# A change to a kernel

A Trainium2 kernel in raw Bass. Each change is traced through the code before it is run; then its result is given, and at the end why.

## The inputs

From the reference program:

~~~python
kernel_name = 'mk_gnn_ffn_d4_gnn_r8_4c58d2'
~~~

The reference program's inputs, by name, type and shape:

~~~text
x: float32 [6250, 256]
src: int32 [100000]
dst: int32 [100000]
edge_attr_64: float32 [100000, 64]
node_vec1: float32 [6250, 1]
L0_gnn_ln_gamma: float32 [256]
L0_gnn_ln_beta: float32 [256]
L0_gnn_Wq: float32 [256, 256]
L0_gnn_bq: float32 [256]
L0_gnn_Wk: float32 [256, 256]
L0_gnn_bk: float32 [256]
L0_gnn_Wv: float32 [256, 256]
L0_gnn_bv: float32 [256]
L0_gnn_Wskip: float32 [256, 256]
L0_gnn_bskip: float32 [256]
L0_ffn_gamma: float32 [256]
L0_ffn_beta: float32 [256]
L0_ffn_Wr: float32 [256, 8]
L0_ffn_br: float32 [8]
L0_ffn_W1: float32 [8, 256, 512]
L0_ffn_b1: float32 [8, 512]
L0_ffn_W2: float32 [8, 512, 256]
L0_ffn_b2: float32 [8, 256]
L1_gnn_w0: float32 [256, 256]
L1_gnn_w1: float32 [256, 256]
L1_ffn_W_gat: float32 [256, 16]
L1_ffn_att_src: float32 [4, 4]
L1_ffn_att_dst: float32 [4, 4]
L1_ffn_b_gat: float32 [16]
L1_ffn_ln_gamma: float32 [16]
L1_ffn_ln_beta: float32 [16]
L1_ffn_W1: float32 [4, 256, 512]
L1_ffn_b1: float32 [4, 512]
L1_ffn_W2: float32 [4, 512, 256]
L1_ffn_b2: float32 [4, 256]
L1_ffn_edge_index: int32 [2, 131072]
L2_gnn_W_self: float32 [256, 256]
L2_gnn_W_func: float32 [256, 256]
L2_gnn_W_att: float32 [1, 576]
L2_ffn_router_w: float32 [8, 256]
L2_ffn_w1: float32 [8, 256, 256]
L2_ffn_b1: float32 [8, 256]
L2_ffn_w2: float32 [8, 256, 256]
L2_ffn_b2: float32 [8, 256]
L3_gnn_weight: float32 [256, 256]
L3_gnn_attn_l: float32 [4, 64]
L3_gnn_attn_r: float32 [4, 64]
L3_ffn_gate_w: float32 [256, 8]
L3_ffn_gate_b: float32 [8]
L3_ffn_w1: float32 [8, 256, 1024]
L3_ffn_b1: float32 [8, 1024]
L3_ffn_w2: float32 [8, 1024, 256]
L3_ffn_b2: float32 [8, 256]
~~~

## The kernel

This version passes the check below. Parts that the changes do not touch are left out, as marked.

~~~python
from contextlib import ExitStack
import concourse.bass as bass
from concourse import mybir
F32 = mybir.dt.float32
BF16 = mybir.dt.bfloat16
I32 = mybir.dt.int32
U32 = mybir.dt.uint32
ALU = mybir.AluOpType
ACT = mybir.ActivationFunctionType
AX = mybir.AxisListType
ds = bass.ds
P = 128
N = 6250
D = 256
DC = D // P
T = -(-N // P)
LAST = N - (T - 1) * P
Q = 4
EPS = 1e-5
GATHERED = 8
FAR = 1.0e30
class Phase:
    def __init__(self, nc, name):
        self.nc, self.name, self.ctx, self.sems = nc, name, ExitStack(), []
    def __enter__(self):
        return self
    def sb(self, name, shape, dt=F32):
        return self.ctx.enter_context(self.nc.sbuf_tensor(f"{self.name}_{name}", shape, dt))
    def ps(self, name, shape, dt=F32):
        return self.ctx.enter_context(self.nc.psum_tensor(f"{self.name}_{name}", shape, dt))
    def sem(self, name):
        s = self.ctx.enter_context(self.nc.semaphore(f"{self.name}_{name}"))
        self.sems.append(s)
        return s
    gathered = []
    def gathered_sem(self, slot):
        self.sems.append(self.gathered[slot])
        return self.gathered[slot]
# ... lines 39 to 50 left out
def steps(eng, n, stages, lead=4, tail=0, unroll=2, in_order=False):
# ... lines 52 to 70 left out
def wait_free(eng, sem, count, q, need=1):
    if not fixed(q) or count >= need:
        eng.wait_ge(sem, count)
def bc(ap, axis, shape):
    return ap.unsqueeze(axis).to_broadcast(shape)
# ... lines 76 to 79 left out
        made = ph.sem("made")
# ... lines 81 to 105 left out
        self.tiles = -(-(self.cols + T) // (2 * Q)) * 2 * Q
        self.quads = self.tiles // Q
# ... lines 108 to 112 left out
    def __init__(self, nc, ph, L, first, n, slots=(0, 1, 2, 3), unroll=4):
        used = [q for q in range(n) if q % unroll in slots]
        assert len(slots) <= 4 and first + len(used) <= L.quads and unroll in (2, 4)
        self.L, self.first, self.n, self.slots, self.unroll = L, first, n, slots, unroll
        self.uses = [len([q for q in used if q % unroll == s]) for s in slots]
        self.rec = ph.sb("moved", [P, len(slots), 5 * Q], I32)
        self.fetched = [ph.sem(f"fetched{k}") for k in range(len(slots))]
        self.stored = [ph.gathered_sem(4 + k) for k in range(len(slots))]
        self.taken = ph.sem("move_taken")
# ... lines 122 to 135 left out
        self.bound = pool.to_reg(P * self.L.tiles - 1)
# ... lines 137 to 149 left out
    def run(self, block, with_sp=True):
        if with_sp:
            @block.sync
            def _(sp):
                steps(sp, self.n, [(0, self.fetch(sp))], unroll=self.unroll)
                self.fetched_all(sp)
        @block.gpsimd
        def _(pool):
            self.start(pool)
            steps(pool, self.n, [(0, self.move(pool))], unroll=self.unroll)
class Carrier:
    def __init__(self, nc, ph, parts):
        self.parts, self.quads = parts, sum(n for _, _, n in parts)
        self.rec = ph.sb("carried", [P, self.quads, 5 * Q], I32)
        self.fetched = ph.sem("records_fetched")
        self.stored = [ph.gathered_sem(4 + k) for k in range(4)]
        self.taken = ph.sem("records_taken")
    def fetch(self, sp):
        at = 0
        for L, first, n in self.parts:
# ... lines 170 to 173 left out
    def landed(self, sp):
        for k in range(4):
            uses = len(range(k, self.quads, 4))
            if uses:
                sp.wait_ge(self.stored[k], 16 * Q * uses)
# ... lines 179 to 191 left out
    def run(self, block, with_sp=True):
        if with_sp:
            @block.sync
            def _(sp):
                self.fetch(sp)
                self.landed(sp)
        @block.gpsimd
        def _(pool):
            self.start(pool)
            self.move(pool, 0, self.quads)
class Unmoved:
    def __init__(self, lists):
        self.lists, self.next = lists, [0] * len(lists)
    def take(self, quads):
        parts = []
        for k, L in enumerate(self.lists):
# ... lines 208 to 213 left out
    def moved(self, L):
        return self.next[self.lists.index(L)] == L.columns
def make_edges(nc, ctx, L, extra=False):
    sb = lambda n, s, dt: ctx.enter_context(nc.sbuf_tensor(f"{L.name}_{n}", s, dt))
    L.src = sb("src", [P, L.tiles], I32)
    L.dst = sb("dst", [P, L.tiles], F32)
    L.extra = sb("extra", [P, L.tiles], F32) if extra else None
    L.block = sb("block", [1, L.tiles], I32)
# ... lines 222 to 224 left out
        loaded = ph.sem("loaded")
        with nc.Block() as block:
            @block.sync
            def _(sp):
                sp.dma_start(rec[:].rearrange("p t k -> p (t k)"),
                             L.dram.rearrange("(p t) k -> p (t k)", p=P)).then_inc(loaded, 16)
                sp.dma_start(L.block[:], L.block_d).then_inc(loaded, 16)
                sp.wait_ge(loaded, 32)
# ... lines 233 to 240 left out
def count_edges(nc, core, L, src_d, dst_d, attr_d=None, watt_d=None, beside=None, clear=None):
    C, K, TE = L.cols, L.chunk, L.tiles
    G = C // K
# ... lines 244 to 248 left out
    with Phase(nc, f"count_{L.name}") as ph:
        carrier = Carrier(nc, ph, beside) if beside else None
        cq = -(-C // Q)
        W = cq * Q
        src = ph.sb("src", [P, W], I32)
        dst = ph.sb("dst", [P, W], I32)
        di = ph.sb("di", [P, W], I32)
        buck = ph.sb("buck", [P, W])
        far = ph.sb("far", [P, W])
# ... lines 258 to 262 left out
        quads = lambda ap: ap.rearrange("p (c j) -> p c j", j=Q)
        FT = TE // 8
        fill = ph.sb("fill", [P, FT, 4], I32)
        NB = 4
        oh = ph.sb("oh", [P, NB, C], BF16)
        at = ph.sb("at", [P, NB, C])
        same = ph.sb("same", [P, 2, G, K])
        groups = ph.sb("groups", [P, T, G + 1])
        before = ph.sb("before", [P, T, G + 1])
        keep = ph.sb("keep", [P, T, G + 1])
        base = ph.sb("base", [P, T])
# ... lines 274 to 284 left out
        block_sb = ph.sb("block", [1, TE], I32)
# ... lines 286 to 308 left out
        with nc.Block() as block:
# ... lines 310 to 347 left out
            def _(dve):
# ... lines 349 to 411 left out
                for k in range(T):
                    if k >= NB:
                        dve.wait_ge(summed, k - NB + 1)
                    dve.scalar_tensor_tensor(out=by_group(at[:, k % NB, :]), in0=by_group(buck[:, 0:C]),
                                             scalar=float(k), in1=bc(before[:, k, 0:G], 2, [P, G, K]),
                                             op0=ALU.is_equal, op1=ALU.mult).then_inc(looked, 1)
# ... lines 418 to 448 left out
            def _(pe):
# ... lines 450 to 453 left out
                for k in range(T):
                    pe.wait_ge(looked, k + 1)
                    for h in range(2):
                        ins = pe.matmul(place[:, h, 0:C // 2], core.ident[:],
                                        at[:, k % NB, h * (C // 2):(h + 1) * (C // 2)],
# ... lines 459 to 466 left out
                ins.then_inc(blksum, 1)
            @block.gpsimd
            def _(pool):
                pool.iota(slot_i[:], pattern=[[1, TE]], base=0, channel_multiplier=0).then_inc(slots, 1)
                if attr_d is not None:
                    pool.wait_ge(attr_in, 16)
                    for q in range(NA):
                        par = q % AB
                        pool.wait_ge(att_sem[par], 16 * parts_in * (q // AB + 1))
                        pool.tensor_tensor(attr[:, par], attr[:, par], bc(w3[:], 1, [P, AC, 64]), ALU.mult
                                           ).then_inc(weighed, 1)
                if carrier:
# ... lines 479 to 493 stand in the diff
        self.mark(ins)
        self.eng.wait_ge(self.sem, self.first + self.k)
def copy_f(dve, out, in_):
    return dve.tensor_scalar(out, in_, 1.0, None, ALU.mult)
def rows_of(table, t, a=0, b=None):
    return table[ds(t * P, P), a:(table.shape[1] if b is None else b)]
def statistics(nc, core, inp, name, beside=None):
    with Phase(nc, name) as ph:
        st = ph.sb("st", [P, T, 6])
        half = ph.sb("half", [P, T])
        mean = ph.sb("mean", [P, T])
# ... lines 505 to 508 left out
        with nc.Block() as block:
# ... lines 510 to 538 left out
            def _(act):
                act.wait_ge(own2, 8)
                act.activation(sq[:], ve[:], ACT.Sqrt).then_inc(sq_ready, 1)
def normalize(nc, core, out, name, add=True, beside=None):
    with Phase(nc, name) as ph:
        z_ready = ph.sem("z_ready")
        carrier = Carrier(nc, ph, beside) if beside else None
        with nc.Block() as block:
# ... lines 547 to 549 left out
            def _(act):
                def scale(t, par):
                    act.activation(out[:, ds(t, 1), :].rearrange("p o d -> p (o d)"),
                                   core.x[:, ds(t, 1), :].rearrange("p o d -> p (o d)"), ACT.Identity,
                                   bias=core.nmean[:, ds(t, 1)], scale=core.rstd[:, ds(t, 1)]).then_inc(z_ready, 1)
                steps(act, T, [(0, scale)])
# ... lines 556 to 567 left out
        got, turned, copied = [ph.sem(n) for n in ("got", "turned", "copied")]
        pieces = []
        for k, (dst, w) in enumerate(parts):
# ... lines 571 to 574 left out
            def _(sp):
                for k, dst, w, r0, n in pieces:
                    sp.dma_start(raw[0:n, k, :], w[r0:r0 + n, :]).then_inc(got, 16)
# ... lines 578 to 596 left out
def project(nc, core, name, inp, nout, w_loads, w_sb=None, bias_loads=(), affine=None, add_to_x=False,
            stores=(), keep_z=None, to_sbuf=(), att=(), att_loads=(), beside=None):
    with Phase(nc, name) as ph:
        carrier = Carrier(nc, ph, beside) if beside else None
        W = w_sb if w_sb is not None else ph.sb("w", [P, DC, nout])
# ... lines 602 to 608 left out
        bias = ph.sb("bias", [P, nout]) if bias_loads else None
# ... lines 610 to 612 left out
        (loaded, z_raw, aff, z_ready, turned, zt_ready, out_done, evac, own_att, sbuf_done, xadd) = [
            ph.sem(n) for n in ("loaded", "z_raw", "affine", "z_ready", "turned", "zt_ready", "out_done", "evac",
                                "own_att", "sbuf_done", "xadd")]
        st = [ph.sem("stored0"), ph.sem("stored1")]
# ... lines 617 to 742 left out
G4 = 4
S8 = 8
def gather_quad(pool, table, ix, rows, sem, bound):
    for j in range(Q):
        pool.indirect_dma_start(rows[:, j, :], None, table, bass.IndirectOffsetOnAxis(ap=ix[:, j:j + 1], axis=0),
                                bounds_check=bound, oob_is_err=False).then_inc(sem, 16)
def blocks_of(nc, engine, L, q, tiles=Q):
    _, vals = nc.values_load_multi_w_load_instructions(L.block[0:1, ds(q * tiles, tiles)], engines=(engine,),
                                                       min_val=0, max_val=T - 1,
                                                       skip_runtime_bounds_check_because="made below T on chip")
    return vals
def edge_max(nc, core, L, name, heads, table, width, val, best, queries=None, extra=None, kept=None,
             beside=None, along=None, s_out=None):
    H, W, dot = heads, width, queries is not None
    R = table.shape[1] if along is not None else W
    with Phase(nc, name) as ph:
        ix = ph.sb("ix", [P, G4, Q], I32)
        rows = ph.sb("rows", [P, G4, Q, R])
        laid = [ph.sem(f"laid{k}") for k in range(G4)] if along is not None else None
        parts = ph.sb("parts", [P, 2, P], BF16)
        rem = ph.sb("rem", [P, 2, Q * H])
        far = ph.sb("far", [P, G4, Q, P], BF16)
        pt = ph.sb("pt", [P, 2, P], BF16)
        sel = ph.sb("sel", [P, Q * H, P], BF16)
        top = ph.sb("top", [P, Q, H])
        ptp = ph.ps("ptp", [P, P], BF16)
        mx = ph.ps("mx", [P, 4, 512])
# ... lines 770 to 774 left out
        got = [ph.gathered_sem(k) for k in range(G4)]
        s4 = ph.sb("s4", [P, S8, Q, P], BF16)
        s_stored = [ph.sem(f"s_stored{k}") for k in range(S8)] if s_out is not None else None
        minus_far = ph.sb("minus_far", [P, 1])
        if dot:
            st = ph.sb("st", [P, 2, Q, P])
            prod = ph.sb("prod", [P, Q, W])
            stp = ph.ps("stp", [P, Q, P], BF16)
# ... lines 783 to 788 left out
                def lay(q, slot):
                    sp.wait_ge(got[slot], (q - slot) * (16 * Q // G4) + 16 * Q)
                    sp.dma_start(along[:, ds(q * Q, Q), :], rows[:, slot, :, W:R]).then_inc(laid[slot], 16)
# ... lines 792 to 830 left out
                def index(q, slot):
                    wait_free(act, got[slot % G4], (q - slot % G4) * (16 * Q // G4), q)
                    act.copy(ix[:, slot % G4, :], L.src[:, ds(q * Q, Q)]).then_inc(ix_ready, 1)
                def copy_st(q, slot):
                    act.wait_ge(st_turned, q + 1)
                    wait_free(act, q_done, q - 1, q)
                    act.copy(st[:, slot % 2], stp[:]).then_inc(st_ready, 1)
                def copy_pt(q, slot):
                    act.wait_ge(pt_turned, q + 1)
                    wait_free(act, mx_done, (q - 1) * Q, q)
                    act.copy(pt[:, slot % 2, :], ptp[:]).then_inc(pt_ready, 1)
                def exclude(q, slot):
                    act.wait_ge(s_ready, q + 1)
                    wait_free(act, mx_done, (q - 3) * Q, q)
                    act.activation(far[:, slot % G4], s4[:, slot], ACT.Identity, bias=minus_far[:],
                                   scale=FAR).then_inc(far_ready, 1)
# ... lines 847 to 866 left out
                def turn_parts(q, slot):
                    pe.wait_ge(parts_own, (q + 1) * 5)
                    wait_free(pe, pt_ready, q, q)
                    pe.transpose(ptp[:], parts[:, slot % 2, :],
                                 core.ident_b[:]).then_inc(pt_turned, 1)
# ... lines 872 to 967 left out
def edge_sum(nc, core, L, name, acc, width, table=None, heads=0, val=None, ma=None, slope=None,
             scale=1.0, along=None, beside=None, fold=False):
    H, W = heads, width
    HA = H * (2 if slope is not None else 1)
    R = W + H
    with Phase(nc, name) as ph:
        ix = ph.sb("ix", [P, G4, Q], I32)
        assert not fold or (H == 1 and along is not None)
        rows = ph.sb("rows", [P, G4, Q, R if fold else W])
        s4 = ph.sb("s4", [P, G4 if H else S8, Q, P])
        one_set = ph.sem("one_set")
        o = ph.ps("o", [P, Q, 512])
        (ix_ready, taken, s_ready, out_done, acc_own, rows_used) = [ph.sem(n) for n in (
            "ix_ready", "taken", "s_ready", "out_done", "acc_own", "rows_used")]
# ... lines 982 to 989 left out
            st = ph.sb("st", [P, 2, Q, P], BF16)
            wr = ph.sb("weighted", [P, 2, Q, H if fold else R])
            me = ph.sb("me", [P, 2, Q, HA])
# ... lines 993 to 995 left out
            stp = ph.ps("stp", [P, 2, 2 * Q, P], BF16)
            mep = ph.ps("mep", [P, 2, 512])
# ... lines 998 to 1003 left out
        with nc.Block() as block:
# ... lines 1005 to 1036 left out
                def index(q, slot):
                    wait_free(act, got[slot % G4], (q - slot % G4) * (16 * Q // G4), q)
                    act.copy(ix[:, slot % G4, :], L.src[:, ds(q * Q, Q)]).then_inc(ix_ready, 1)
                def copy_st(q, slot):
                    act.wait_ge(st_turned, q + 1)
                    wait_free(act, me_done, q - 1, q)
                    act.copy(st[:, slot % 2], stp[:, slot % 2, 0:Q]).then_inc(st_ready, 1)
# ... lines 1044 to 1108 left out
            def _(dve):
                if H:
                    oe = Own(dve, e_own, e_per)
# ... lines 1112 to 1117 left out
                    hi, mid, lo = (ma_parts[:, :, k, :] for k in range(3))
# ... lines 1119 to 1123 left out
                    if fold:
                        dve.memset(rows[:, :, :, W:R], 1.0).then_inc(one_set, 1)
                def onehot(q, slot):
                    if H:
                        wait_free(dve, st_turned, q - 7, q)
                        wait_free(dve, wide_ready, q - 7, q)
                    else:
                        wait_free(dve, out_done, (q - 7) * Q, q)
                    dve.tensor_tensor((s4b if H else s4)[:, slot], bc(core.row[:], 1, [P, Q, P]),
                                      bc(L.dst[:, ds(q * Q, Q)], 2, [P, Q, P]), ALU.is_equal).then_inc(s_ready, 1)
                def exponent(q, slot):
                    if slope is None:
                        yield
                    dve.wait_ge(me_done, q + 1)
                    wait_free(dve, ex_ready, q - 1, q)
                    oe.at(q)
                    eb, mb, v = e[:, slot % 2], me[:, slot % 2], val[:, ds(q * Q, Q), :]
# ... lines 1141 to 1143 left out
                    oe.wait()
                    if slope is None:
                        oe.mark(dve.tensor_tensor(eb, v, mb, ALU.subtract))
                    else:
                        oe.mark(dve.tensor_tensor(eb, v, mb[:, :, H:], ALU.add))
                        yield
                        oe.wait()
# ... lines 1151 to 1153 left out
                        oe.wait()
                        oe.mark(dve.tensor_tensor(eb, eb, mb[:, :, 0:H], ALU.subtract))
                def weigh(q, slot):
                    yield
                    dve.wait_ge(ex_ready, q + 1)
                    dve.wait_ge(got[slot % G4], (q - slot % G4) * (per_quad // G4) + per_quad)
                    src = rows[:, slot % G4]
                    r = wr[:, slot % 2]
                    c = W // H
                    by_head = lambda ap: ap.rearrange("p q (h c) -> p q h c", h=H)
                    dve.tensor_tensor(by_head(r[:, :, 0:W]), by_head(src), bc(r[:, :, W:R], 3, [P, Q, H, c]),
                                      ALU.mult).then_inc(rows_used, 1)
                def add(q, slot):
                    b = blocks_of(nc, mybir.EngineType.DVE, L, q)
                    for j in range(Q):
                        dve.wait_ge(out_done, q * Q + (j + 1))
                        wait_free(dve, acc_own, q * Q + j, q)
                        a = acc[:, ds(b[j], 1), :]
                        dve.tensor_tensor(a, a, o[:, j, 0:R].unsqueeze(1), ALU.add).then_inc(acc_own, 1)
                        yield
                if H:
                    steps(dve, n, [(0, onehot), (2, exponent)] + [(4, weigh)] * (not fold)
# ... lines 1176 to 1181 stand in the diff
        tb = ph.sb("tb", [P, 2, table.shape[1]]) if table is not None else None
        v = ph.sb("v", [P, 2, D])
        den = ph.sb("den", [P, T, 2 * heads]) if heads else None
        has = ph.sb("has", [P, T, 2]) if select else None
        got = [ph.sem("got0"), ph.sem("got1")]
        own, pre = ph.sem("own"), ph.sem("pre")
        per = 1 + 2 * (heads > 0) + 2 * select
        carrier = Carrier(nc, ph, beside) if beside else None
        with nc.Block() as block:
            if carrier:
                carrier.run(block, with_sp=table is None)
            if table is not None:
                @block.sync
                def _(sp):
                    if carrier:
                        carrier.fetch(sp)
                    def load(t, par):
                        wait_free(sp, own, (t - 1) * per, t)
                        sp.dma_start(tb[:, par, :], rows_of(table, t)).then_inc(got[par], 16)
                    steps(sp, T, [(0, load)])
# ... lines 1202 to 1204 left out
            def _(dve):
# ... lines 1206 to 1214 left out
                def tile(t, par):
# ... lines 1216 to 1218 left out
                    if heads:
                        c = W // heads
                        wait_free(dve, own, t * per - per, t)
# ... lines 1222 to 1224 left out
                        dve.wait_ge(got[par], (t - par) * 8 + 16)
                        own_part = tb[:, par, D:2 * D] if select else tb[:, par, 0:D]
# ... lines 1227 to 1235 left out
class Core:
    def __init__(self, nc, ctx):
        sb = lambda n, s, dt=F32: ctx.enter_context(nc.sbuf_tensor(n, s, dt))
# ... lines 1239 to 1242 left out
        self.row = sb("row", [P, P])
        self.part = sb("part", [P, 1])
        self.ident_b = sb("ident_b", [P, P], BF16)
        self.ident4_b = sb("ident4_b", [P, 4, P], BF16)
        Phase.gathered = [ctx.enter_context(nc.semaphore(f"gathered{k}")) for k in range(GATHERED)]
# ... lines 1248 to 1251 left out
        zeroed, got = ph.sem("zeroed"), ph.sem("got")
        with nc.Block() as block:
            @block.vector
            def _(dve):
                dve.memset(core.x[:, T - 1, :], 0.0).then_inc(zeroed, 1)
            @block.sync
            def _(sp):
                sp.dma_start(core.x[:, 0:T - 1, :], x[0:(T - 1) * P, :].rearrange("(t p) d -> p t d", p=P)).then_inc(got, 16)
                sp.wait_ge(zeroed, 1)
                sp.dma_start(core.x[0:LAST, T - 1, :], x[(T - 1) * P:N, :]).then_inc(got, 16)
                sp.wait_ge(got, 32)
# ... lines 1263 to 1267 left out
            def _(sp):
                sp.dma_start(out[0:(T - 1) * P, :].rearrange("(t p) d -> p t d", p=P), core.x[:, 0:T - 1, :]).then_inc(stored, 16)
                sp.dma_start(out[(T - 1) * P:N, :], core.x[0:LAST, T - 1, :]).then_inc(stored, 16)
                sp.wait_ge(stored, 32)
def fill(nc, name, items):
    with Phase(nc, name) as ph:
        with nc.Block() as block:
            @block.vector
            def _(dve):
                for ap, v in items:
                    dve.memset(ap, v)
def layer0_gnn(nc, core, main, unmoved, w):
    pairs = nc.dram_tensor("pairs", [T * P, 2 * D], F32).ap()
    along = nc.dram_tensor("along", [P, main.tiles, D], F32).ap()
    skip = nc.dram_tensor("skip", [T * P, D], F32).ap()
    with ExitStack() as ctx:
        sb = lambda n, s, dt=F32: ctx.enter_context(nc.sbuf_tensor(n, s, dt))
        acc = sb("l0_acc", [P, T, D + 4])
# ... lines 1286 to 1299 left out
        best = sb("l0_best", [P, T, 4])
        score = sb("l0_score", [P, main.tiles, 4])
# ... lines 1302 to 1317 left out
        sb = lambda n, s, dt=F32: ctx.enter_context(nc.sbuf_tensor(f"{name}_{n}", s, dt))
# ... lines 1319 to 1322 left out
def route(nc, core, R, logits, mode, capacity=None, beside=None):
# ... lines 1324 to 1356 left out
                def _(sp):
                    carrier.fetch(sp)
                    carrier.landed(sp)
            @block.gpsimd
            def _(pool):
                pool.iota(run_i[:], pattern=[[1, runs]], base=0, channel_multiplier=0).then_inc(numbered, 1)
                if carrier:
                    carrier.start(pool)
                    carrier.move(pool, 0, carrier.quads)
# ... lines 1366 to 1374 left out
            def _(pe):
                pe.wait_ge(ranked, 1)
                pe.matmul(pre[:], core.tri[:], flat(both[:]), start=True, stop=True)
                pe.matmul(totp[:], core.ones[:], flat(both[:]), start=True, stop=True).then_inc(counted, 1)
# ... lines 1379 to 1465 left out
        rows = ph.sb("rows", [P, G4, D])
        ix = ph.sb("ix", [P, G4, K], I32)
        staged, taken = [ph.sem(n) for n in ("staged", "taken")]
# ... lines 1469 to 1471 left out
            def _(sp):
                for g in range(G4):
                    sp.wait_ge(put[g], 16 * K * len(range(g, T, G4)))
            @block.scalar
            def _(act):
                def stage(t, slot):
                    wait_free(act, put[slot], (t - slot) * (16 * K // G4), t)
                    act.copy(ix[:, slot, :], R.put[:, ds(t, 1), :].rearrange("p o k -> p (o k)"))
                    act.copy(rows[:, slot, :], z[:, ds(t, 1), :].rearrange("p o d -> p (o d)")).then_inc(staged, 1)
                steps(act, T, [(0, stage)], unroll=G4)
# ... lines 1482 to 1493 left out
def experts(nc, core, R, sorted_rows, results, w1, b1, w2, b2, act_fn, beside=None):
# ... lines 1495 to 1630 left out
            def _(act):
                def stage(t, slot):
                    wait_free(act, got[slot], (t - slot) * (16 * K // G4), t)
                    act.copy(ix[:, slot, :], R.take[:, ds(t, 1), :].rearrange("p o k -> p (o k)")).then_inc(staged, 1)
                steps(act, T, [(0, stage)], unroll=G4)
# ... lines 1636 to 1681 left out
def mixture(nc, core, name, logits, mode, k, z, w1, b1, w2, b2, act_fn, capacity=None, beside=(None, None)):
    with ExitStack() as ctx:
        R = Routing(nc, ctx, name, w1.shape[0], k)
# ... lines 1685 to 1720 left out
def layer3_ffn(nc, core, w):
    E = w["w1"].shape[0]
# ... lines 1723 to 1731 left out
def gat_self(nc, core, acc, ma, own_rows):
    H, C = 4, 4
# ... lines 1734 to 1752 left out
            def _(act):
                act.wait_ge(ready, 1)
                act.activation(flat(ex[:]), flat(ex[:]), ACT.Exp).then_inc(done, 1)
def gat_sum(nc, core, L, acc, kept, ma, s_in, slope):
    H, W = 4, 16
    HA, R, B = 2 * H, W + H, 8
# ... lines 1759 to 1780 left out
            def _(sp):
                def load(q, slot):
                    wait_free(sp, out_done, q - 7, q)
                    sp.dma_start(s8[:, slot], s_in[:, ds(q * B, B), :]).then_inc(s_loaded[slot], 16)
                steps(sp, n, [(0, load)], unroll=S8, lead=8)
# ... lines 1786 to 1813 left out
                def copy_st(q, slot):
                    act.wait_ge(st_turned, q + 1)
                    wait_free(act, me_done, q - 1, q)
                    act.copy(st[:, slot % 2], stp[:, slot % 2]).then_inc(st_ready, 1)
                def expo(q, slot):
                    act.wait_ge(e_own, (q + 1) * 4)
                    wait_free(act, parts_own, (q - 1) * 2, q)
                    act.activation(wr[:, slot % 2, :, W:R], e[:, slot % 2], ACT.Exp).then_inc(ex_ready, 1)
# ... lines 1822 to 1894 left out
def gat_scores(nc, core, acc, scores, w):
    H, C = 4, 4
# ... lines 1897 to 1909 left out
            def _(sp):
                for k, a in enumerate((w["b_gat"], w["ln_gamma"], w["ln_beta"])):
                    sp.dma_start(cst[:, k, :], a.rearrange("(o n) -> o n", o=1).to_broadcast([P, F])
                                 ).then_inc(loaded, 16)
# ... lines 1914 to 1945 left out
            def _(act):
                act.wait_ge(own, 13)
                act.activation(root[:], var[:], ACT.Sqrt).then_inc(rooted, 1)
def layer1_ffn(nc, core, gat, unmoved, w):
    HE = 16
    table = nc.dram_tensor("gat_table", [T * P, 4 + HE], F32).ap()
    onehots = nc.dram_tensor("gat_onehots", [P, gat.tiles, P], BF16).ap()
    with ExitStack() as ctx:
# ... lines 1954 to 1956 left out
        ma = sb("gat_ma", [P, T, 8])
        acc = sb("gat_acc", [P, T, HE + 4])
        own_rows = sb("gat_own", [P, T, 4 + HE])
        statistics(nc, core, core.x, "gat_stat", beside=unmoved.take(3))
        with nc.sbuf_tensor("gat_kept", [P, gat.tiles, 4 + HE], F32) as kept:
            project(nc, core, "gat_proj", core.x, HE, [(0, w["W_gat"])],
                    stores=[(table, "out", 0, HE, 4), (table, a_src, 0, 4, 0)],
                    to_sbuf=[(own_rows[:, :, 4:], 0)],
                    att=[(a_src, 0, 4, 4), (ma[:, :, 4:], 0, 4, 4)],
                    att_loads=[(0, w["att_src"].rearrange("(o h) e -> o (h e)", o=1)),
                               (1, w["att_dst"].rearrange("(o h) e -> o (h e)", o=1))],
                    beside=unmoved.take(gat.columns))
            assert unmoved.moved(gat)
            with ExitStack() as c4:
                make_edges(nc, c4, gat)
                load_edges(nc, gat)
                copy_all(nc, "gat_copy", [(ma[:, :, 0:4], a_src[:]), (own_rows[:, :, 0:4], a_src[:])])
                edge_max(nc, core, gat, "gat_max", 4, table, 4 + HE, kept[:, :, 0:4], ma[:, :, 0:4], kept=kept,
                         s_out=onehots)
                gat_self(nc, core, acc, ma, own_rows)
                gat_sum(nc, core, gat, acc, kept, ma, onehots, 0.2)
        gat_scores(nc, core, acc, scores, w)
        with nc.sbuf_tensor("gat_z", [P, T, D], F32) as z:
            normalize(nc, core, z, "gat_norm", add=False)
            mixture(nc, core, "m1", scores, "top", 2, z, w["W1"], w["b1"], w["W2"], w["b2"], ACT.Gelu)
def copy_all(nc, name, pairs):
    with Phase(nc, name) as ph:
        with nc.Block() as block:
            @block.vector
            def _(dve):
# ... lines 1987 to 2013 stand in the diff
    table = nc.dram_tensor("l3_table", [T * P, D + 4], F32).ap()
    left = nc.dram_tensor("l3_left", [T * P, 4], F32).ap()
    with ExitStack() as ctx:
        sb = lambda n, s, dt=F32: ctx.enter_context(nc.sbuf_tensor(n, s, dt))
        al = sb("l3_al", [P, T, H])
        ar = sb("l3_ar", [P, T, H])
        statistics(nc, core, core.x, "l3_stat")
        project(nc, core, "l3_proj", core.x, D, [(0, w["weight"])],
                stores=[(table, "out", 0, D, 0), (left, al, 0, H, 0), (table, ar, 0, H, D)],
                att=[(al, 0, H, C), (ar, 0, H, C)],
                att_loads=[(0, w["attn_l"].rearrange("(o h) e -> o (h e)", o=1)),
                           (1, w["attn_r"].rearrange("(o h) e -> o (h e)", o=1))])
        with Phase(nc, "l3_mix") as ph:
            idx = ph.sb("idx", [P, T, 2], I32)
            ix = ph.sb("ix", [P, G4, 2], I32)
            rows = ph.sb("rows", [P, G4, D + 4])
# ... lines 2030 to 2035 left out
            zeroed, listed, staged, taken, kept, own, ready, done, mix = [ph.sem(n) for n in (
                "zeroed", "listed", "staged", "taken", "kept", "own", "ready", "done", "mix")]
            got = [ph.gathered_sem(k) for k in range(G4)]
            with nc.Block() as block:
# ... lines 2040 to 2049 left out
                def _(act):
                    act.wait_ge(listed, 64)
                    def stage(t, slot):
                        wait_free(act, got[slot], (t - slot) * 8, t)
# ... lines 2054 to 2057 left out
                    act.activation(alpha[:].rearrange("p t h -> p (t h)"), alpha[:].rearrange("p t h -> p (t h)"),
                                   ACT.Exp).then_inc(done, 1)
                @block.gpsimd
                def _(pool):
                    bound = pool.to_reg(N - 1)
                    def gather(t, slot):
                        wait_free(pool, kept, t - 3, t)
                        pool.wait_ge(staged, t + 1)
                        pool.sem_inc(taken, 1)
                        pool.indirect_dma_start(rows[:, slot, :], None, table,
                                                bass.IndirectOffsetOnAxis(ap=ix[:, slot, 0:1], axis=0),
                                                bounds_check=bound, oob_is_err=False).then_inc(got[slot], 16)
                        pool.indirect_dma_start(lrow[:, slot, :], None, left,
                                                bass.IndirectOffsetOnAxis(ap=ix[:, slot, 1:2], axis=0),
                                                bounds_check=bound, oob_is_err=False).then_inc(got[slot], 16)
# ... lines 2073 to 2107 left out
def gnn_stack_kernel(nc, a, out):
    w = [{k[len(p):]: v for k, v in a.items() if k.startswith(p)} for p in LAYERS]
    E = a["src"].shape[0]
# ... lines 2111 to 2156 left out
~~~

## The check

Each version is built for the chip and then run in the instruction-level simulator with its race detector on. The run must end, and the outputs must be finite and agree with the reference within bounds. A version can fail by a data race, a semaphore race, a deadlock, NaN or inf, wrong values, a read of memory that it has not written, or a refusal by the build. The simulator fills memory that was never written with NaN and refuses most reads of bytes that still belong to an earlier tile. The race detector takes semaphore waits and drains, with what follows from them, as order. Queue order serves between TensorE's matmuls and transposes, except in the row-tile case below; on another engine it does not order a compute instruction's write after an earlier compute instruction's read, whatever the distance. It also counts as data races, when nothing orders them, two engines on one PSUM bank and 32-partition quadrant, reads included; two matmuls from different row tiles of one tiling mode into one bank and quadrant; and two Pool instructions in which different Q7 cores both read or both write the same 16 partitions, the cores being counted from each operand's start partition. A wait on an engine's compute instruction covers its earlier compute instructions. Most reads of SBUF or PSUM bytes last written under another tensor's name are refused, padding included.

## Change 1, to the kernel above

~~~diff
--- before.py
+++ after.py
@@ -479,15 +479,15 @@
                     carrier.start(pool)
                     carrier.move(pool, 0, carrier.quads)
 class Own:
-    def __init__(self, eng, sem, per, base=0):
-        self.eng, self.sem, self.per, self.base = eng, sem, per, base
+    def __init__(self, eng, sem, per, base=0, most=None):
+        self.eng, self.sem, self.per, self.base, self.most = eng, sem, per, base, most or per
     def at(self, q):
         self.first, self.k = q * self.per + self.base, 0
         return self
     def mark(self, ins):
         self.k += 1
         ins.then_inc(self.sem, 1)
-        assert self.k <= self.per
+        assert self.k <= self.most
     def wait(self):
         self.eng.wait_ge(self.sem, self.first + self.k)
     def then(self, ins):
@@ -1176,6 +1176,274 @@
                           + [(7 if fold else 6, add)], unroll=S8, lead=8)
                 else:
                     steps(dve, n, [(0, onehot), (3, add)], unroll=S8, lead=8)
+def edge_softmax(nc, core, L, name, table, along, acc, val, zd, slope):
+    n, U, CH, W, G = L.quads, 24, 8, D, 3
+    R = W + 1
+    assert n % CH == 0 and U == CH * G
+    with Phase(nc, name) as ph:
+        ix = ph.sb("ix", [P, G4, Q], I32)
+        rows = ph.sb("rows", [P, G4, Q, table.shape[1]])
+        s4 = ph.sb("s4", [P, U, Q, P], BF16)
+        parts = ph.sb("parts", [P, 2, P], BF16)
+        rem = ph.sb("rem", [P, 2, Q])
+        far = ph.sb("far", [P, G4, Q, P], BF16)
+        pt = ph.sb("pt", [P, 2, P], BF16)
+        sel = ph.sb("sel", [P, Q, P], BF16)
+        minus_far = ph.sb("minus_far", [P, 1])
+        top = ph.sb("top", [P, Q])
+        best = ph.sb("best", [P, T, 1])
+        now = ph.sb("now", [P, G, T, 2])
+        now_parts = ph.sb("now_parts", [P, G, T, 3, 2], BF16)
+        now_rest = ph.sb("now_rest", [P, T, 2])
+        drop = ph.sb("drop", [P, G])
+        fade = ph.sb("fade", [P, G])
+        laid_rows = ph.sb("laid_rows", [P, G4, Q, R])
+        st = ph.sb("st", [P, 2, Q, P], BF16)
+        me = ph.sb("me", [P, 2, Q, 2])
+        e = ph.sb("e", [P, 2, Q, 1])
+        ex = ph.sb("ex", [P, 2, Q, 1])
+        ws = ph.sb("ws", [P, G4, Q, P])
+        BK = 3
+        o = ph.ps("o", [P, BK, 512])
+        mx = ph.ps("mx", [P, 2, 512])
+        stp = ph.ps("stp", [P, 2 * Q, P], BF16)
+        ptp = ph.ps("ptp", [P, 8, P], BF16)[:, 0, :]
+        mep = ph.ps("mep", [P, 512])
+        (made, ix_ready, taken, val_ready, parts_own, far_ready, pt_turned, pt_ready, mx_done, top_own, upd_own,
+         s_ready, refreshed, fade_ready, faded, st_turned, st_ready, me_done, e_own, ex_ready, ws_ready, out_done,
+         acc_own, begun) = [ph.sem(k) for k in (
+             "made", "ix_ready", "taken", "val_ready", "parts_own", "far_ready", "pt_turned", "pt_ready", "mx_done",
+             "top_own", "upd_own", "s_ready", "refreshed", "fade_ready", "faded", "st_turned", "st_ready", "me_done",
+             "e_own", "ex_ready", "ws_ready", "out_done", "acc_own", "begun")]
+        got = [ph.gathered_sem(k) for k in range(G4)]
+        laid = [ph.sem(f"laid{k}") for k in range(G4)]
+        loaded = [ph.sem(f"loaded{k}") for k in range(G4)]
+        landed = lambda q, slot: (q - slot % G4) * (16 * Q // G4) + 16 * Q
+        moved = lambda q, slot: (q - slot % G4) * (16 // G4) + 16
+        with nc.Block() as block:
+            @block.sync
+            def _(sp):
+                def lay(q, slot):
+                    sp.wait_ge(got[slot], landed(q, slot))
+                    sp.dma_start(along[:, ds(q * Q, Q), :], rows[:, slot, :, 0:W]).then_inc(laid[slot], 16)
+                def load(q, slot):
+                    sp.wait_ge(laid[slot], moved(q, slot))
+                    wait_free(sp, out_done, (q - 3) * Q, q)
+                    sp.dma_start(laid_rows[:, slot, :, 0:W], along[:, ds(q * Q, Q), :]).then_inc(loaded[slot], 16)
+                steps(sp, n, [(16, load), (3, lay)], unroll=G4, lead=20)
+            @block.gpsimd
+            def _(pool):
+                pool.memset(minus_far[:], -FAR).then_inc(made, 1)
+                pool.memset(sel[:], 0.0).then_inc(made, 1)
+                for k in range(3):
+                    pool.wait_ge(made, k + 2)
+                    pool.affine_select(out=sel[:], in_=sel[:], compare_op=ALU.not_equal, fill=1.0,
+                                       base=-k * Q, pattern=[[-1, Q], [0, P]],
+                                       channel_multiplier=1).then_inc(made, 1)
+                bound = pool.to_reg(N - 1)
+                def gather(q, slot):
+                    wait_free(pool, val_ready, q - (G4 - 1), q)
+                    wait_free(pool, laid[slot], (q - slot) * (16 // G4), q, G4)
+                    pool.wait_ge(ix_ready, q + 1)
+                    pool.sem_inc(taken, 1)
+                    gather_quad(pool, table, ix[:, slot], rows[:, slot], got[slot], bound)
+                steps(pool, n, [(0, gather)], unroll=G4, lead=8)
+            @block.scalar
+            def _(act):
+                def index(q, slot):
+                    wait_free(act, got[slot % G4], (q - slot % G4) * (16 * Q // G4), q)
+                    act.copy(ix[:, slot % G4, :], L.src[:, ds(q * Q, Q)]).then_inc(ix_ready, 1)
+                def exclude(q, slot):
+                    act.wait_ge(s_ready, q + 1)
+                    wait_free(act, mx_done, (q - 3) * Q, q)
+                    act.activation(far[:, slot % G4], s4[:, slot], ACT.Identity, bias=minus_far[:],
+                                   scale=FAR).then_inc(far_ready, 1)
+                def copy_pt(q, slot):
+                    act.wait_ge(pt_turned, q + 1)
+                    wait_free(act, mx_done, (q - 1) * Q, q)
+                    act.copy(pt[:, slot % 2, :], ptp).then_inc(pt_ready, 1)
+                def fading(q, slot):
+                    if slot % CH == CH - 1:
+                        act.wait_ge(refreshed, q + 1)
+                        act.activation(fade[:, slot // CH:slot // CH + 1], drop[:, slot // CH:slot // CH + 1], ACT.Exp
+                                       ).then_inc(fade_ready, CH)
+                def copy_st(q, slot):
+                    act.wait_ge(st_turned, q + 1)
+                    wait_free(act, me_done, q - 1, q)
+                    act.copy(st[:, slot % 2], stp[:, 0:Q]).then_inc(st_ready, 1)
+                def expo(q, slot):
+                    act.wait_ge(e_own, (q + 1) * 4)
+                    wait_free(act, ws_ready, q - 1, q)
+                    act.activation(ex[:, slot % 2], e[:, slot % 2], ACT.Exp).then_inc(ex_ready, 1)
+                def weigh_s(q, slot):
+                    act.wait_ge(ex_ready, q + 1)
+                    wait_free(act, out_done, (q - 3) * Q, q)
+                    for j in range(Q):
+                        ins = act.activation(ws[:, slot % G4, j, :], s4[:, slot, j, :], ACT.Identity,
+                                             scale=ex[:, slot % 2, j, :])
+                    ins.then_inc(ws_ready, 1)
+                act.wait_ge(made, 1)
+                steps(act, n, [(0, index), (3, exclude), (5, copy_pt), (9, fading), (15, copy_st), (18, expo),
+                               (19, weigh_s)], unroll=U, lead=n + U)
+            @block.tensor
+            def _(pe):
+                pe.wait_ge(made, 5)
+                pe.wait_ge(begun, 5)
+                def turn_parts(q, slot):
+                    pe.wait_ge(parts_own, (q + 1) * 5)
+                    wait_free(pe, pt_ready, q, q)
+                    pe.transpose(ptp, parts[:, slot % 2, :], core.ident_b[:]).then_inc(pt_turned, 1)
+                def spread(q, slot):
+                    pe.wait_ge(pt_ready, q + 1)
+                    pe.wait_ge(far_ready, q + 1)
+                    wait_free(pe, top_own, q - 1, q)
+                    for j in range(Q):
+                        out = mx[:, slot % 2, j * P:(j + 1) * P]
+                        pe.matmul(out, far[:, slot % G4, j, :], core.ident_b[:], start=True, stop=False,
+                                  skip_group_check=True)
+                        pe.matmul(out, sel[:, j, :], pt[:, slot % 2, :], start=False, stop=True,
+                                  skip_group_check=True).then_inc(mx_done, 1)
+                def turn_s(q, slot):
+                    pe.wait_ge(s_ready, q + 1)
+                    wait_free(pe, st_ready, q, q)
+                    for j in range(Q):
+                        ins = pe.transpose(stp[:, j, :], s4[:, slot, j, :], core.ident_b[:])
+                    ins.then_inc(st_turned, 1)
+                def maxima(q, slot):
+                    b = blocks_of(nc, mybir.EngineType.PE, L, q)
+                    pe.wait_ge(st_ready, q + 1)
+                    pe.wait_ge(refreshed, q + (CH - slot % CH))
+                    wait_free(pe, e_own, q * 4, q)
+                    for j in range(Q):
+                        ins = pe.matmul(mep[:, j * 6:(j + 1) * 6], st[:, slot % 2, j, :],
+                                        now_parts[:, slot // CH, ds(b[j], 1)].rearrange("p o k h -> p (o k h)"),
+                                        start=True, stop=True)
+                    ins.then_inc(me_done, 1)
+                def collect(q, slot):
+                    pe.wait_ge(loaded[slot % G4], moved(q, slot))
+                    pe.wait_ge(ws_ready, q + 1)
+                    for j in range(Q):
+                        wait_free(pe, acc_own, q * Q + (j - BK + 1), q)
+                        pe.matmul(o[:, (slot * Q + j) % BK, 0:R], ws[:, slot % G4, j, :], laid_rows[:, slot % G4, j, :],
+                                  start=True, stop=True).then_inc(out_done, 1)
+                steps(pe, n, [(16, maxima), (15, turn_s), (5, turn_parts), (6, spread), (20, collect)], unroll=U,
+                      lead=n + U, in_order=True)
+            @block.vector
+            def _(dve):
+                dve.memset(parts[:], 0.0).then_inc(begun, 1)
+                dve.memset(best[:], -FAR).then_inc(begun, 1)
+                dve.memset(now[:, :, :, 0:1], -FAR).then_inc(begun, 1)
+                dve.tensor_copy(now[:, :, :, 1:2], bc(zd, 1, [P, G, T, 1])).then_inc(begun, 1)
+                dve.memset(laid_rows[:, :, :, W:R], 1.0).then_inc(begun, 1)
+                dve.memset(acc[:], 0.0).then_inc(begun, 1)
+                dve.wait_ge(begun, 6)
+                op, oe, orf = Own(dve, parts_own, 5), Own(dve, e_own, 4), Own(dve, refreshed, 1, 1 - CH, CH)
+                def onehot(q, slot):
+                    wait_free(dve, ws_ready, q - (U - 1), q)
+                    dve.tensor_tensor(s4[:, slot], bc(core.row[:], 1, [P, Q, P]),
+                                      bc(L.dst[:, ds(q * Q, Q)], 2, [P, Q, P]), ALU.is_equal).then_inc(s_ready, 1)
+                def score(q, slot):
+                    dve.wait_ge(got[slot % G4], landed(q, slot))
+                    dve.tensor_tensor(val[:, ds(q * Q, Q), :], rows[:, slot % G4, :, W:W + 1],
+                                      L.extra[:, ds(q * Q, Q)].unsqueeze(2), ALU.add).then_inc(val_ready, 1)
+                    yield
+                def split(q, slot):
+                    dve.wait_ge(val_ready, q + 1)
+                    op.at(q)
+                    v = val[:, ds(q * Q, Q), :].rearrange("p q o -> p (q o)")
+                    hi, mid, lo = (parts[:, slot % 2, k * Q:(k + 1) * Q] for k in range(3))
+                    r = rem[:, slot % 2, :]
+                    wait_free(dve, pt_turned, q - 1, q)
+                    op.mark(copy_f(dve, hi, v))
+                    yield
+                    op.wait()
+                    op.mark(dve.tensor_tensor(r, v, hi, ALU.subtract))
+                    yield
+                    op.wait()
+                    op.mark(dve.tensor_copy(mid, r))
+                    yield
+                    op.wait()
+                    op.mark(dve.tensor_tensor(r, r, mid, ALU.subtract))
+                    yield
+                    op.wait()
+                    op.mark(dve.tensor_copy(lo, r))
+                def update(q, slot):
+                    b = blocks_of(nc, mybir.EngineType.DVE, L, q)
+                    wait_free(dve, upd_own, q * Q, q)
+                    dve.wait_ge(mx_done, q * Q + Q)
+                    dve.tensor_reduce(top[:], mx[:, slot % 2, :].rearrange("p (q k) -> p q k", q=Q), AX.X,
+                                      ALU.max).then_inc(top_own, 1)
+                    yield
+                    dve.wait_ge(top_own, q + 1)
+                    for j in range(Q):
+                        wait_free(dve, upd_own, q * Q + j, q)
+                        m = best[:, ds(b[j], 1), :]
+                        dve.tensor_tensor(m, m, top[:, j:j + 1].unsqueeze(1), ALU.max).then_inc(upd_own, 1)
+                        yield
+                def refresh(q, slot):
+                    if slot % CH < CH - 1:
+                        return
+                    g = slot // CH
+                    b = blocks_of(nc, mybir.EngineType.DVE, L, q - (CH - 1))
+                    dve.wait_ge(upd_own, (q + 1) * Q)
+                    wait_free(dve, me_done, q - (U - 1), q)
+                    orf.at(q)
+                    m = now[:, g, :, 0:1]
+                    hi, mid, lo = (now_parts[:, g, :, k, :] for k in range(3))
+                    orf.mark(dve.tensor_tensor(m, best[:], now[:, g, :, 1:2], ALU.add))
+                    yield
+                    orf.wait()
+                    orf.mark(dve.scalar_tensor_tensor(out=m, in0=m, scalar=slope, in1=m, op0=ALU.mult, op1=ALU.max))
+                    yield
+                    orf.wait()
+                    orf.mark(dve.tensor_copy(hi, now[:, g]))
+                    yield
+                    orf.wait()
+                    orf.mark(dve.tensor_tensor(now_rest[:], now[:, g], hi, ALU.subtract))
+                    yield
+                    orf.wait()
+                    orf.mark(dve.tensor_copy(mid, now_rest[:]))
+                    yield
+                    orf.wait()
+                    orf.mark(dve.tensor_tensor(now_rest[:], now_rest[:], mid, ALU.subtract))
+                    yield
+                    orf.wait()
+                    orf.mark(dve.tensor_copy(lo, now_rest[:]))
+                    orf.mark(dve.tensor_tensor(drop[:, g:g + 1].unsqueeze(1), now[:, (g + G - 1) % G, ds(b[0], 1), 0:1],
+                                               now[:, g, ds(b[0], 1), 0:1], ALU.subtract))
+                def exponent(q, slot):
+                    dve.wait_ge(me_done, q + 1)
+                    wait_free(dve, ex_ready, q - 1, q)
+                    oe.at(q)
+                    eb, mb, v = e[:, slot % 2], me[:, slot % 2], val[:, ds(q * Q, Q), :]
+                    oe.mark(dve.tensor_reduce(mb, mep[:, 0:Q * 6].rearrange("p (q k h) -> p q h k", q=Q, k=3),
+                                              AX.X, ALU.add))
+                    yield
+                    oe.wait()
+                    oe.mark(dve.tensor_tensor(eb, v, mb[:, :, 1:2], ALU.add))
+                    yield
+                    oe.wait()
+                    oe.mark(dve.scalar_tensor_tensor(out=eb, in0=eb, scalar=slope, in1=eb, op0=ALU.mult, op1=ALU.max))
+                    yield
+                    oe.wait()
+                    oe.mark(dve.tensor_tensor(eb, eb, mb[:, :, 0:1], ALU.subtract))
+                def add(q, slot):
+                    b = blocks_of(nc, mybir.EngineType.DVE, L, q)
+                    if slot % CH == 0:
+                        g = slot // CH
+                        dve.wait_ge(fade_ready, q + CH)
+                        wait_free(dve, acc_own, q * Q, q)
+                        a = acc[:, ds(b[0], 1), :]
+                        dve.tensor_scalar(a, a, fade[:, g:g + 1], None, ALU.mult).then_inc(faded, CH)
+                    dve.wait_ge(faded, q + (CH - slot % CH))
+                    for j in range(Q):
+                        dve.wait_ge(out_done, q * Q + (j + 1))
+                        wait_free(dve, acc_own, q * Q + j, q)
+                        a = acc[:, ds(b[j], 1), :]
+                        dve.tensor_tensor(a, a, o[:, (slot * Q + j) % BK, 0:R].unsqueeze(1), ALU.add).then_inc(acc_own, 1)
+                        yield
+                steps(dve, n, [(0, onehot), (3, score), (4, split), (7, update), (8, refresh), (16, exponent),
+                               (21, add)], unroll=U, lead=n + U)
 def finish_gnn(nc, core, name, acc, heads, table=None, select=False, beside=None):
     W = D
     with Phase(nc, name) as ph:
@@ -1987,27 +2255,27 @@
                 for dst, src in pairs:
                     dve.tensor_copy(dst, src)
 def layer2_gnn(nc, core, main, w):
-    feats = nc.dram_tensor("l2_feats", [T * P, 4 + D], F32).ap()
+    feats = nc.dram_tensor("l2_feats", [T * P, D + 4], F32).ap()
     along = nc.dram_tensor("l2_along", [P, main.tiles, D], F32).ap()
     own_part = nc.dram_tensor("l2_own", [T * P, 2 * D], F32).ap()
     with ExitStack() as ctx:
         sb = lambda n, s, dt=F32: ctx.enter_context(nc.sbuf_tensor(n, s, dt))
-        wt = sb("l2_w", [P, DC, 2 * D])
-        z_src = sb("l2_zsrc", [P, T, 4])
-        ma = sb("l2_ma", [P, T, 2])
-        score = sb("l2_score", [P, main.tiles, 1])
-        load_transposed(nc, core, [(wt[:, :, 0:D], w["W_self"]), (wt[:, :, D:], w["W_func"])], "l2_turn")
-        statistics(nc, core, core.x, "l2_stat")
-        fill(nc, "l2_fill", [(z_src[:], 0.0), (ma[:], -FAR)])
-        project(nc, core, "l2_proj", core.x, 2 * D, [], w_sb=wt, add_to_x=True,
-                stores=[(feats, "out", D, 2 * D, 4), (own_part, "z", 0, D, 0), (own_part, "out", 0, D, D),
-                        (feats, z_src, 0, 4, 0)],
-                att=[(z_src[:, :, 0:1], D, 1, D), (ma[:, :, 1:2], D, 1, D)],
-                att_loads=[(0, w["W_att"][0:1, 0:D]), (1, w["W_att"][0:1, D:2 * D])])
-        edge_max(nc, core, main, "l2_max", 1, feats, 4, score, ma[:, :, 0:1], extra=main.extra, along=along)
+        zd = sb("l2_zd", [P, T, 1])
         acc = sb("l2_acc", [P, T, D + 1])
-        fill(nc, "l2_fill_acc", [(acc[:], 0.0)])
-        edge_sum(nc, core, main, "l2_sum", acc, D, heads=1, val=score, ma=ma, slope=0.01, along=along, fold=True)
+        with ExitStack() as early:
+            sb = lambda n, s, dt=F32: early.enter_context(nc.sbuf_tensor(n, s, dt))
+            wt = sb("l2_w", [P, DC, 2 * D])
+            z_src = sb("l2_zsrc", [P, T, 4])
+            load_transposed(nc, core, [(wt[:, :, 0:D], w["W_self"]), (wt[:, :, D:], w["W_func"])], "l2_turn")
+            statistics(nc, core, core.x, "l2_stat")
+            fill(nc, "l2_fill", [(z_src[:], 0.0)])
+            project(nc, core, "l2_proj", core.x, 2 * D, [], w_sb=wt, add_to_x=True,
+                    stores=[(feats, "out", D, 2 * D, 0), (own_part, "z", 0, D, 0), (own_part, "out", 0, D, D),
+                            (feats, z_src, 0, 4, D)],
+                    att=[(z_src[:, :, 0:1], D, 1, D), (zd[:], D, 1, D)],
+                    att_loads=[(0, w["W_att"][0:1, 0:D]), (1, w["W_att"][0:1, D:2 * D])])
+        with nc.sbuf_tensor("l2_score", [P, main.tiles, 1], F32) as score:
+            edge_softmax(nc, core, main, "l2_edges", feats, along, acc, score, zd[:], 0.01)
         finish_gnn(nc, core, "l2_finish", acc, 1, table=own_part, select=True)
 def layer3_gnn(nc, core, src_d, dst_d, w):
     H, C = 4, D // 4
~~~

### Trace

1. Hunks in order.
   - `Own` gains `most`; only the assert bound changes.
   - `edge_softmax` is new. It adds SBUF tiles, PSUM `o` (3 banks), `mx` (2), `stp`, `ptp`, `mep`, 24 named semaphores plus `laid`, `loaded` and `got`, and work on five engines.
   - `layer2_gnn` swaps the `feats` layout to features 0:D and score at D, replaces `ma` by `zd`, scopes `wt` and `z_src`, and calls `edge_softmax` in place of `edge_max` and `edge_sum`.

2. `Own`. For old callers `most or per` equals `per`. For `orf`, per=1, base=-7, most=8. At q=7, `first` = 0 and eight marks follow (add, slope, hi, subtract, mid, subtract, lo, drop), giving 8. At q=15, `first` = 8 and the end is 16. PE waits `q + (CH - slot % CH)`: q=0 waits 8, q=7 waits 8, q=8 waits 16. The numbers agree.

3. PSUM. `stp` is 8*128*2 = 2048 bytes, `ptp` the same, `mep` 2048. The sum 3+2+1+1+1 is 8 banks, exactly full, and every engine's operand has a bank of its own.
   SBUF, if tiles are about 832: x 50 KB, acc 50 KB, lists 13 KB, rows 16.6 KB, s4 24.6 KB, laid_rows 16.4 KB, ws 8.2 KB, far 4 KB, score 3.3 KB, the rest about 12 KB. That is roughly 199 KB of about 213 KB. The exact tile count is left out.

4. Layout. `table` has D+4 columns. `rows[..., W:W+1]` with W=256 reads z_src column 0, stored at D; `lay` takes 0:W. `z_src` is filled before the projection. `zd` is not filled and rests on the `att` output of every tile; those lines are left out, but layer 3 passes unfilled `al` and `ar` the same way and stores them. `acc` is D+1 wide as before, and `dve.memset(acc[:], 0.0)` is closed by `wait_ge(begun, 6)`.

5. Does the running softmax give the right numbers? The chunk maximum `now[:, g]` is leaky(best + zd), and `e` is leaky(val + zd) minus the same value recovered from three bf16 parts. Chunk 0 reads group 2, still -1e30, so drop is near -1e30, fade is 0, and 0*0 leaves acc 0. For a block continuing into chunk 1, fade is exp(now[0]-now[1]), at most 1. Blocks beginning inside a chunk have acc 0 and need no fading. An edgeless node goes from -1e28 to -1e28 with fade 1 on acc 0. A block visited again later has an unchanged maximum and fade 1. All of it is finite.

6. Gather ring. gather(4) writes slot 0 after `val_ready` >= 1 and `laid[0]` >= 16, covering score(0) and lay(0). lay(4) is issued only after gather(4), so `laid[0]` cannot pass 16 through another increment before lay(0) ends, although load(0) waits late (offset 16). load(4) rewrites `laid_rows` slot 0 after `out_done` >= 4, which is collect(0). The load reads DRAM after `sp.wait_ge(laid[slot], moved(q, slot))`. The ones column W:R is memset under `begun` 5, which PE waits for; the DMA writes 0:W only.

7. `s4` has 24 slots. onehot(24) waits `ws_ready` >= 1, after weigh_s(0). exclude(0) is earlier on ScalarE, and turn_s(0) precedes `st_turned`, `me_done`, `e_own` and `ex_ready`, so every reader is covered. `far`: exclude(4) waits `mx_done` >= 4. `ws`: weigh_s(4) waits `out_done` >= 4. `parts`: split(2) waits `pt_turned` >= 1.
   `now_parts`: refresh at q=31 waits `me_done` >= 8, so maxima(0..7) are over. `fade[0]` is rewritten after `refreshed` 32, which follows DVE's fade read for chunk 0.

8. The banks of `o`: (4q+j)%3, and 24*4=96 divides by 3, so the wrap is seamless. Item m waits `acc_own` >= m-2, that is, item m-3 has been added. j=3 of quad q needs add(q), j=0. Could that deadlock? PE step i stops in collect(i-20) until DVE step i+1 issues add(i-20). In that same DVE step exponent(i-15) needs maxima(i-15) of PE step i+1. If `steps` issues the deepest stage first, add precedes exponent and the chain moves. If it keeps list order, the engines lock.
   The body of `steps` is left out. The flag `in_order=False`, and PE asking explicitly for `in_order=True`, point to a default that reorders by depth.

9. The same order bears on `best`. refresh(q) reads `best[:]` while update(q+1) in the same step writes its blocks, one at a time. Deepest first: the refresh read is issued, then `tensor_reduce(top)`, then `wait_ge(top_own, ...)`, which covers the earlier read before the write. Under list order that write would be unordered after the read. With the default inferred in step 8 it is closed.

10. Other lock candidates. PE runs maxima, turn_s, turn_parts and spread before collect, so ScalarE's copy_st(i-15) and copy_pt(i-5) never need the blocked part. maxima(i-16) at a chunk start needs refresh(i-9), DVE step i-1. SP's load(i-16) waits collect(i-20) while lay(i-3) stands behind it; DVE step i+1 needs gather(i-2), freed by lay(i-6), SP step i-3. onehot(i) needs weigh_s(i-24), ScalarE step i-5. There is slack everywhere.

11. Matmul legality. `mep` gets four 6-column groups with start=True, each complete in itself, so clearing written-bits loses no sum. `mx` pairs run start then accumulate, one j at a time. `collect` is fp32 by fp32, 257 columns, within a bank. `sel` is built with waits 2, 3, 4 and PE waits 5. Transposes write bf16 pairs contiguously. `top` is rewritten after `upd_own` >= q*Q.

12. Increments of 8: `.then_inc(fade_ready, CH)` and `.then_inc(faded, CH)`. Add at q=0 waits 8, at q=8 waits 16, so the counts match. The Trainium skill's overview of key constraints says compute semaphores go by 1; whether the builder refuses 8 is not shown. `assert n % CH == 0` needs quads divisible by 8, while the printed rounding guarantees only an even number. About 782 columns would give 208 quads, which divides.

13. Weighing. No printed line yields a certain fault. Residual risks are the quad count, the increment of 8, and the stage order of `steps` (a hang if it is list order). The riskiest new access is refresh reading `best[:]` beside update's write, closed by `dve.wait_ge(top_own, q + 1)` under deepest-first order. The forecast is a pass.

Verdict before the run: it passes the check (chance of passing: 72 in 100).

### Result

The version passed the check. It also gave the right result on a Trainium2 chip.

## Why change 1 passed

A near version deadlocked:

~~~text
DeadlockException: Deadlock detected!
simulate(): machine quiescent with 9 timeline(s) still parked — deadlock:
  Core 0: DVE waits for PE, PE waits for DVE.
  The program has branches, so an instruction said to be still to come may never run.
  Core 0: DVE is stuck at I-51558 (EventSemaphore, just before kernel.py:1419): l2_edges_me_done (Sem198) is 5 and must be >= 6. PE I-35543 (Matmult, kernel.py:1318) would add 1, but comes 10 instructions after I-35503, where PE is stuck; 202 more instructions would add to it.
[cut]
~~~

From that version to this one:

~~~diff
--- before.py
+++ after.py
@@ -1436,5 +1436,4 @@
                         a = acc[:, ds(b[0], 1), :]
                         dve.tensor_scalar(a, a, fade[:, g:g + 1], None, ALU.mult).then_inc(faded, CH)
-                        yield
                     dve.wait_ge(faded, q + (CH - slot % CH))
                     for j in range(Q):
~~~

The tightest place is the `o` ring with `BK = 3`. In `collect`, PE waits `acc_own >= q * Q + (j - BK + 1)`, so `j = 3` of quad 0 needs `acc_own >= 1`, the first addition of `add(0)`. PE runs in order, so `maxima(5)`, one step later, stands behind that wait. On DVE, `add(0)` (offset 21) and `exponent(5)` (offset 16) fall in the same step, 21. DVE must issue the `j = 0` addition before `dve.wait_ge(me_done, q + 1)`.

This version does: no `yield` stands between the `tensor_scalar` by `fade` and the loop. The first piece of `add` therefore holds the fade, the `faded` wait and the `j = 0` addition.

The near version had a `yield` there, at chunk starts only. That ended the first piece after the fade, so `exponent(5)` came next. Its message fits: DVE waits for `l2_edges_me_done` >= 6 at 5, after `maxima(0..4)`. PE is stuck at I-35503, 10 instructions before the Matmult that would add 1; likely this is `collect(0)` at `j = 3`. The stage order in `steps` is not printed, but the two runs fit deepest first.

The rule comes from code and message: a producer that frees PE must be issued before a wait that only later PE work meets.

The trace in hindsight. The forecast was right. Step 8 decided it: it found the exact cycle, with `collect` holding PE and `exponent` needing the next `maxima`. It closed the cycle on a guess about `steps`, whose body is left out, and treated `add` as one unit. It never asked which piece a `yield` cuts off, the point on which the near version fails. Step 9 rests on the same guess; step 4 rests on unseen `att` lines. The pass settles the quad count, the builder's acceptance of increments of 8, and the hang doubt.

To carry over. When stages are generators interleaved on one in-order queue and share a ring shorter than a quad's outputs, check at each `yield` whether another stage's wait can now precede the instruction that frees the other engine, chunk-start branches included.
